# A change to a kernel

A Trainium2 kernel in Tile. Each change is traced through the code before it is run; then its result is given, and at the end why.

## The inputs

The reference program's inputs, by name, type and shape:

~~~text
L0_attn_x: float32 [4, 1024, 256]
L0_attn_wq: float32 [256, 256]
L0_attn_w_down: float32 [256, 128]
L0_attn_wk_up: float32 [128, 256]
L0_attn_wv_up: float32 [128, 256]
L0_attn_wo: float32 [256, 256]
L0_ffn_q_nw: float32 [255, 256]
L0_ffn_q_nb: float32 [255]
L0_ffn_q_w1: float32 [256, 256, 16]
L0_ffn_q_b1: float32 [256, 16]
L0_ffn_q_w2: float32 [256, 16, 256]
L0_ffn_q_b2: float32 [256, 256]
L0_ffn_k_nw: float32 [255, 256]
L0_ffn_k_nb: float32 [255]
L0_ffn_k_w1: float32 [256, 256, 16]
L0_ffn_k_b1: float32 [256, 16]
L0_ffn_k_w2: float32 [256, 16, 256]
L0_ffn_k_b2: float32 [256, 256]
L0_ffn_v_nw: float32 [255, 256]
L0_ffn_v_nb: float32 [255]
L0_ffn_v_w1: float32 [256, 256, 16]
L0_ffn_v_b1: float32 [256, 16]
L0_ffn_v_w2: float32 [256, 16, 256]
L0_ffn_v_b2: float32 [256, 256]
L0_ffn_f_nw: float32 [255, 256]
L0_ffn_f_nb: float32 [255]
L0_ffn_f_w1: float32 [256, 256, 16]
L0_ffn_f_b1: float32 [256, 16]
L0_ffn_f_w2: float32 [256, 16, 256]
L0_ffn_f_b2: float32 [256, 256]
~~~

## The kernel

This version passes the check below. Parts that the changes do not touch are left out, as marked.

~~~python
import math
from contextlib import ExitStack, contextmanager
from itertools import chain, islice
import numpy as np
import concourse.bacc as bacc
import concourse.bass as bass
import concourse.tile as tile
from concourse import mybir
from concourse._compat import with_exitstack
from concourse.bass_utils import run_bass_kernel_spmd
from concourse.bass_types import dram_disjoint_views
from concourse.masks import make_identity, make_upper_triangular
F32 = mybir.dt.float32
BF16 = mybir.dt.bfloat16
I32 = mybir.dt.int32
AF = mybir.ActivationFunctionType
ALU = mybir.AluOpType
AX = mybir.AxisListType
PSUM = bass.MemoryType.PSUM
DRAM = bass.MemoryType.DRAM
P = 128
B, T, E = 4, 1024, 256
NTOK = B * T
NT = NTOK // P
TPB = T // P
KC = E // P
# ... lines 27 to 29 left out
LW = 16
EPB = P // LW
NBLK = LEAVES // EPB
TOP = 5
SUB = EPB - 1
W1W = P + EPB
B2G = 4
B2R = 3 * B2G * EPB
B2S = E // B2G
B2W = NBLK * B2S + E - B2S
NGRP = (NTOK - NBLK) // P + NBLK
GCOL = 64
NSLOT = NGRP * P
FFFS = ("q", "k", "v", "f")
GT = 4
GTOK = GT * P
H = 16
HD = E // H
HPAD = 32
# ... lines 49 to 51 left out
C_JC, C_G, C_B, C_N2, C_EID, C_PID = 0, 32, 96, 128, 256, 257
C_COLS = 258
def bc(ap, axis, n):
    v = ap.unsqueeze(axis)
    shape = list(v.shape)
    shape[axis] = n
    return v.to_broadcast(shape)
@with_exitstack
def macaron_kernel(ctx: ExitStack, tc: tile.TileContext, a: dict, out: bass.AP):
    nc = tc.nc
    const = ctx.enter_context(tc.tile_pool(name="const", bufs=1))
    resid = ctx.enter_context(tc.tile_pool(name="resid", bufs=1))
    dram = ctx.enter_context(tc.tile_pool(name="dram", bufs=1, space=DRAM))
    psum = {}
    @contextmanager
    def banks(pairs, singles, few=0):
        with ExitStack() as es:
            for key, bufs in (("two", pairs), ("big", singles), ("sm", few)):
                if bufs:
                    psum[key] = es.enter_context(
                        tc.tile_pool(name=f"p{key}", bufs=bufs, space=PSUM, reuse_waits="tile")
# ... lines 73 to 85 left out
    def sm(shape):
        return bank("sm", shape)
    xres = resid.tile([P, NT, E], F32, name="xres")
    moments = [resid.tile([P, NT, 2], F32, name=f"moments{i}") for i in range(2)]
    xn = None
    def busy(n):
        pw = big([P, 2 * P])
        for _ in range(2 * n):
# ... lines 94 to 103 left out
    tri = const.tile([P, P], BF16, name="tri")
    make_upper_triangular(nc, tri, 1.0, diag=False)
    ones = const.tile([P, P], BF16, name="ones")
    nc.gpsimd.memset(ones, 1.0)
    cst = const.tile([P, C_COLS], F32, name="cst")
    nc.sync.dma_start(cst, a["cst"])
    pid = cst[:, C_PID : C_PID + 1]
    top = const.tile([P, KC, len(FFFS), NBLK], F32, name="top")
    thr = const.tile([P, 2], F32, name="thr")
    unused = const.tile([P, 1], F32, name="unused")
    identb = const.tile([P, P], BF16, name="identb")
    nc.vector.tensor_copy(identb, ident)
    anc = const.tile([P, 3, NBLK], BF16, name="anc")
    rights = const.tile([P, 3, NBLK], F32, name="rights")
# ... lines 118 to 124 stand in the diff
    with tc.tile_pool(name="nodes", bufs=2) as np_, banks(0, 8):
        nwT = np_.tile([P, KC, len(FFFS), 2 * P], F32, name="nwT", bufs=1)
        nc.vector.memset(thr, 0.0)
        for f, nm in enumerate(FFFS):
            pt = [sm([P, 2 * P]) for _ in range(KC)]
# ... lines 130 to 148 left out
        nc.vector.memset(mod32, 0.0)
        t1 = np_.tile([P, 1], F32, name="t1", bufs=1)
        for q in range(1, 4):
# ... lines 152 to 161 stand in the diff
            for i, v in enumerate((2.0**k - 1.0, -(2.0 ** (TOP - k)), 2.0 ** (k - 1))):
                nc.vector.memset(level[:, i, k - 1 : k], v)
        past = np_.tile([P, TOP], F32, name="past", bufs=1)
        nc.vector.tensor_scalar(past, level[:, 0], mod32, None, ALU.is_le)
# ... lines 166 to 178 left out
        part = np_.tile([P, 3, NBLK], F32, name="part", bufs=1)
# ... lines 180 to 185 left out
        own = np_.tile([P, 3], F32, name="own", bufs=1)
# ... lines 187 to 206 left out
        for r in range(B2G):
            nc.vector.memset(group[:, :, r], float(r))
        nc.vector.tensor_scalar(
            fours,
            group[:NBLK].rearrange("p s r e -> p (s r e)"),
            t1[:NBLK],
# ... lines 213 to 226 stand in the diff
        part = [pool.tile([P, n], BF16, name=f"b2_part{s}", bufs=1) for s in range(3)]
# ... lines 228 to 248 stand in the diff
    def clear(queue, rows):
        n, width = rows.shape
        return queue.dma_start(
            rows.rearrange("(g p) c -> p g c", p=P), bc(zero[:, :width], 1, n // P)
        )
# ... lines 254 to 263 left out
        nc.scalar.activation(s, var, AF.Sqrt, scale=E / (E - 1.0))
# ... lines 265 to 270 left out
    def transposed(pool, src, nm, bufs=None):
        pt = sm([P, KC, P])
        for c in range(KC):
            nc.tensor.transpose(pt[:, c, :], src[:, c * P : (c + 1) * P], ident)
        dst = pool.tile([P, KC, P], F32, name=nm, tag=nm, bufs=bufs)
        nc.scalar.copy(dst, pt)
# ... lines 277 to 284 stand in the diff
        for i in range(0, n, 2):
            w = min(2, n - i)
            pt = sm([P, KC, 2 * P])
            for k in range(w):
                for c in range(KC):
# ... lines 290 to 332 left out
    def tiles_of(pool, n):
        whole = 2.0**23
        ng = pool.tile(list(n.shape), F32, name="ng", tag=f"ng{n.shape[-1]}", bufs=2)
        nc.vector.tensor_scalar(ng, n, 0.0, 1.0 / P, ALU.max, ALU.mult)
        nc.vector.tensor_scalar(ng, ng, 0.5 - 0.5 / P, whole, ALU.add, ALU.add)
        nc.vector.tensor_scalar_add(ng, ng, -whole)
        return ng
    def ends_of(pool, nm, ng, base):
        end = pool.tile([P, NBLK], F32, name=nm, tag=nm)
        onesf = cst[:, C_B + 1 : C_B + 2].to_broadcast([P, NBLK])
        nc.vector.tensor_tensor_scan(end, onesf, ng, base, ALU.mult, ALU.add)
        return end
    def counts(pool, acc, t):
        pc = sm([P, NBLK])
        nc.tensor.matmul(pc, ones, acc[:, t], start=True, stop=True)
# ... lines 348 to 411 stand in the diff
        nc.vector.tensor_copy(gblk[:, :NGRP], gb[:1, :NGRP])
        nc.vector.tensor_copy(gblk[:, NGRP:], end[:1, NBLK - 1 :])
        nc.vector.tensor_scalar(sel, gb[: 3 * NBLK, :], mod32[: 3 * NBLK], None, ALU.is_equal)
# ... lines 415 to 500 stand in the diff
        if f != 3:
            tc.keep_in_program_order(dma)
        return w2
    PART = [(hf, c) for hf in range(LEAVES // P) for c in range(KC)]
    def load_part(pool, f, hf, c, bufs=2):
        raw = pool.tile([P, P, LW], F32, name=f"raw_{FFFS[f]}{hf}{c}", tag="raw", bufs=bufs)
        nc.sync.dma_start(raw, a[f"{FFFS[f]}_w1"][hf * P : (hf + 1) * P, c * P : (c + 1) * P])
        return raw
    def load_raw(pool, f, bufs=2):
        return [load_part(pool, f, *p, bufs) for p in PART[:bufs]]
    def load_b1(pool, f):
        b1 = pool.tile([3 * NBLK, W1W], F32, name=f"b1_{FFFS[f]}", tag="b1", bufs=2)
# ... lines 513 to 535 stand in the diff
        sub = pool.tile([P, KC, SUB * NBLK], F32, name=f"sub_{FFFS[f]}", tag="sub")
        nc.sync.dma_start(sub, below[f].rearrange("p (c n) -> p c n", c=KC))
        for n in (1, 2, 4):
            lo = NBLK * (n - 1)
            nc.gpsimd.tensor_copy(
                w1[:, :, :, P + n - 1 : P + 2 * n - 1],
                sub[:, :, lo : lo + NBLK * n].rearrange("p c (b j) -> p c b j", j=n),
            )
        for k, (hf, c) in enumerate(PART):
            raw = raws.pop(0)
            dst = w1[:, c, hf * nb_half : (hf + 1) * nb_half, :P].rearrange(
                "p b (e l) -> p l b e", l=LW
            )
            for l0 in range(0, LW, 4):
                pw = sm([P, 4, P])
                for l in range(4):
                    nc.tensor.transpose(pw[:, l, :], raw[:, :, l0 + l], ident)
                src = pw.rearrange("p l (b e) -> p l b e", e=EPB)
                if l0 % 8 and on_both:
                    nc.vector.tensor_copy(dst[:, l0 : l0 + 4], src)
                else:
                    nc.scalar.copy(dst[:, l0 : l0 + 4], src)
                if l0 + 4 == LW and k + 1 + len(raws) < len(PART):
                    raws.append(load_part(pool, f, *PART[k + 1 + len(raws)], bufs))
                yield
# ... lines 561 to 594 stand in the diff
            if (g - lo) % REGS == 0:
                n = min(REGS, hi - g)
                _, vals = nc.values_load_multi_w_load_instructions(
                    gblk[:, g : g + n],
                    engines=[mybir.EngineType.PE],
# ... lines 600 to 627 left out
            last = mask.rearrange("p r (a b) -> p r a b", b=2)
# ... lines 629 to 635 left out
            nc.vector.tensor_tensor(
                hm.rearrange("p (e l) -> p e l", l=LW),
                ph[:, :P].rearrange("p (e l) -> p e l", l=LW),
                bc(mask[:, 0], 2, LW),
# ... lines 640 to 648 stand in the diff
            nc.tensor.transpose(pt[:, 0], hm, ident)
            nc.tensor.matmul(
                pt[:B2R, 1],
                mask.rearrange("p r e -> p (r e)"),
                identb,
                start=True,
                stop=True,
            )
# ... lines 657 to 663 stand in the diff
            n = blk.pop(g)
            nc.tensor.matmul(po, hid, w2[:, bass.ds(n, 1), :], start=True, stop=False)
# ... lines 666 to 676 stand in the diff
                    oob_is_err=False,
                )
# ... lines 679 to 694 stand in the diff
                yield
    def load_b2(queue, pool, f):
        b2s = pool.tile([B2R, B2W], BF16, name=f"b2s_{FFFS[f]}", tag="b2s")
        queue.dma_start(b2s, b2i[f])
        return b2s
    def fetch(pool, f, t, slot, bufs=3, tag=None, to=None):
# ... lines 701 to 704 left out
        nc.gpsimd.indirect_dma_start(
            out=y,
            out_offset=None,
# ... lines 708 to 725 left out
        pr = to or pool.tile([P, T], F32, name="pr", tag="pr")
        rs = pool.tile([P, 1], F32, name="rs", tag="rs", bufs=4)
        yield pr, rs
        nc.scalar.activation(pr, ps, AF.Exp, bias=mx, scale=1.0 / math.sqrt(E), accum_out=rs)
    def weigh(pool, vb, t, pr, rs):
        pT = pool.tile([P, TPB, P], F32, name="pT", tag="pT")
        hb = TPB // 2
        for h, copy in enumerate((nc.vector.tensor_copy, nc.scalar.copy)):
            pt = sm([P, hb, P])
            for j in range(hb):
                n0 = (h * hb + j) * P
                nc.tensor.transpose(pt[:, j, :], pr[:, n0 : n0 + P], ident)
            copy(pT[:, h * hb : (h + 1) * hb], pt)
        yield
        po = sm([P, E])
        for j in range(TPB):
# ... lines 742 to 747 stand in the diff
            for g in gens:
                for _ in g:
                    pass
        def stage(es, name, bufs, side="left"):
            return es.enter_context(
# ... lines 753 to 763 stand in the diff
            def hots_of(pool, n):
                oh = pool.tile([P, NT, n * NBLK], BF16, name=f"oh{n}")
                acc = pool.tile([P, NT + 1, n * NBLK], BF16, name=f"acc{n}")
                nc.vector.memset(acc[:, 0], 0.0)
                return oh, acc
            def with_steps(main, *sides):
                side = chain(*sides)
                for _ in main:
                    next(side, None)
                drain(side)
            qs = ExitStack()
            with ExitStack() as ws, banks(0, 8):
                wp = stage(ws, "w", 1)
# ... lines 777 to 791 stand in the diff
                        else:
                            mom = moments[1]
                        scale, shift = [None] * NT, [None] * NT
                        def both(lo, n, tag=""):
                            sc = both_norms(hp, mom[:, lo : lo + n, 1], n, tag)
                            sh = hp.tile([P, n], F32, name="ln_s", tag="ln_s" + tag)
                            nc.vector.scalar_tensor_tensor(
                                sh, mom[:, lo : lo + n, 0], -1.0, sc, ALU.mult, ALU.mult
                            )
                            scale[lo : lo + n] = [sc[:, i : i + 1] for i in range(n)]
                            shift[lo : lo + n] = [sh[:, i : i + 1] for i in range(n)]
                        def norms(k):
# ... lines 804 to 815 stand in the diff
                            elif lo in (0, NT - TPB):
                                n = TPB if lo else NT - TPB
                                both(lo, n, f"_{n}")
                            for t in ts_:
                                if first or t % 2:
                                    nc.scalar.activation(
# ... lines 822 to 825 left out
                                        scale=scale[t],
                                    )
                                else:
                                    nc.vector.tensor_scalar(
                                        x_of(t),
                                        xres[:, t, :],
                                        mom[:, t, 0:1],
                                        scale[t],
# ... lines 834 to 879 stand in the diff
                qTs = [head.tile([P, KC, T], F32, name=f"qT{n}") for n in range(2)]
                kTs = [head.tile([P, KC, T], F32, name=f"kT{n}") for n in range(2)]
                vbs = [head.tile([P, TPB, E], F32, name="vb0")]
                def value(vb, t, i):
                    fetch(None, 2, t, slot[2], to=vb[:, i, :])
                def turned(pool, f, t, dst, bufs=3, tag=None):
                    y = fetch(pool, f, t, slot[f], bufs, tag)
                    yield
                    pt = sm([P, KC, P])
# ... lines 889 to 891 left out
                def coming():
# ... lines 893 to 895 left out
                    for f, b, dst in ((1, 0, kTs), (0, 0, qTs), (1, 1, kTs)):
                        for i in range(TPB):
                            n = slice(i * P, (i + 1) * P)
                            if len(live) > 2:
                                drain(live.pop(0))
# ... lines 901 to 904 left out
                    for g in live:
                        drain(g)
                        yield
                what = tree(2, AF.Relu, w1, w2, b2s)
                with_steps(leaves(*what), coming())
                spare_leaves(*what)
            rs = ExitStack()
            raw, pf, rp = stage(rs, "raw_f", 1), stage(rs, "place_e", 1), stage(rs, "route_f", 2)
            hot_f = hots_of(stage(rs, "hot_f", 1), 1)
            raws = load_raw(raw, 3)
# ... lines 915 to 924 stand in the diff
                def due(step, where):
                    for do, args in plan.pop((step, where), ()):
                        do(*args)
                coming_in = {}
                def begin(kinds, t):
                    b, i = divmod(t, TPB)
                    m, n = b % 2, slice(i * P, (i + 1) * P)
                    for kind in kinds:
# ... lines 933 to 936 left out
                        g = turned(ap, int(kind == "k"), t, to[:, :, n])
                        next(g)
                        coming_in[kind, t] = g
# ... lines 940 to 955 stand in the diff
                for i, (step, where) in enumerate(
                    ((2, 2), (2, 2), (3, 2), (4, 1), (4, 2), (5, 2), (6, 1), (6, 2))
                ):
                    at(step, where, begin, "v", TPB + i)
                for b in range(1, B - 1):
                    for i in range(TPB):
# ... lines 962 to 982 stand in the diff
                    n = GT - 1 if t == NT - 2 else GT if t is not None and t % GT == GT - 1 else 0
                    if n:
                        paths.append(route(rp, (3,), t - n + 1, *hot_f, n))
# ... lines 986 to 993 left out
                for s in range(NT):
                    b, i = divmod(s, TPB)
                    weights = None
                    if s > 2:
                        weights = begin_weights()
                    if s == 4:
                        drain(second)
                    due(s, 0)
                    to = rp.tile([P, T], F32, name="pr", tag="xT") if s in (2, 3) else None
# ... lines 1003 to 1007 left out
                    drain(scores)
                    if s == 3:
                        second = begin_weights()
                        drain(weights)
                        weights, second = second, begin_weights()
                        drain(weights)
                    elif s > 3:
                        drain(weights)
                        routing(s - 1)
                    due(s, 2)
                before = paths[-1]
# ... lines 1019 to 1025 stand in the diff
                drain(before)
            with ExitStack() as fs, banks(0, 8):
                with in_order():
                    wp, more = stage(fs, "w_f", 1, "right"), stage(rs, "raw2_f", 1)
                    raws += [load_part(more, 3, *p) for p in PART[2:]]
                    w1 = wp.tile([P, KC, NBLK, W1W], F32, name="w1_f", tag="w1")
                    build = load_first(raw, 3, w1, raws, False)
                    for g in path:
# ... lines 1034 to 1052 stand in the diff
                with ExitStack() as fs:
                    ep = stage(fs, "end", 3)
                    for c in range(NT // GT):
                        ts_ = slice(c * GT, (c + 1) * GT)
                        drain(arrive(ep, c * GT, (c + 1) * GT, nc.sync))
# ... lines 1058 to 1063 left out
    def arrive(pool, lo, hi, queue, tag="y", bufs=None):
        ts_ = slice(lo, hi)
# ... lines 1066 to 1071 left out
    def attention():
        QB = 4
        QN = QB * P
        MROW, PROW = HD, HD + 1
        with ExitStack() as es:
            es.enter_context(banks(0, 6, 2))
            busy(13)
            wp = es.enter_context(tc.tile_pool(name="aw", bufs=1, reuse_waits="tile"))
            ap = es.enter_context(tc.tile_pool(name="mla", bufs=2, reuse_waits="tile"))
# ... lines 1081 to 1305 left out
            UNIT, LAG = 12, 10
# ... lines 1307 to 1411 left out
    ffn(first=True, last=False)
    attention()
    ffn(first=False, last=True)
def _constants():
    p = np.arange(P, dtype=np.float32)[:, None]
    cst = np.zeros((P, C_COLS), np.float32)
# ... lines 1418 to 1423 left out
    inv = 1.0 / 10000.0 ** (np.arange(0, HD, 2, dtype=np.float32) / HD)
# ... lines 1425 to 1446 left out
~~~

## The check

Each version is built for the chip and then run in the instruction-level simulator with its race detector on. The run must end, and the outputs must be finite and agree with the reference within bounds. A version can fail by a data race, a semaphore race, a deadlock, NaN or inf, wrong values, a read of memory that it has not written, or a refusal by the build. The simulator fills memory that was never written with NaN and refuses most reads of bytes that still belong to an earlier tile. Tile gives a tile its slot at its first write; tiles of one tag take their slots in the order in which the code first writes them, while other ready work may be reordered; a deadlock over slots is found when the kernel is built. The race detector takes semaphore waits and drains, with what follows from them, as order. Queue order serves between TensorE's matmuls and transposes, except in the row-tile case below; on another engine it does not order a compute instruction's write after an earlier compute instruction's read, whatever the distance. It also counts as data races, when nothing orders them, two engines on one PSUM bank and 32-partition quadrant, reads included; two matmuls from different row tiles of one tiling mode into one bank and quadrant; and two Pool instructions in which different Q7 cores both read or both write the same 16 partitions, the cores being counted from each operand's start partition. A wait on an engine's compute instruction covers its earlier compute instructions. Most reads of SBUF or PSUM bytes last written under another tensor's name are refused, padding included.

## Change 1, to the kernel above

~~~diff
--- before.py
+++ after.py
@@ -118,7 +118,9 @@
     sides = const.tile([P, SUB, 2], F32, name="sides")
     fours = const.tile([NBLK, B2R], BF16, name="fours")
     mod32 = const.tile([P, 1], F32, name="mod32")
-    null = const.tile([P, 1], F32, name="null")
+    lanes = const.tile([P, P], BF16, name="lanes")
+    numbers = const.tile([P, GCOL], BF16, name="numbers")
+    starts = const.tile([P, NT], F32, name="starts")
     b1p = [const.tile([3 * NBLK, W1W], BF16, name=f"b1p_{nm}") for nm in FFFS]
     below = [dram.tile([P, KC * SUB * NBLK], F32, name=f"below_{nm}") for nm in FFFS]
     b2i = [dram.tile([B2R, B2W], BF16, name=f"b2i_{nm}") for nm in FFFS]
@@ -152,10 +154,9 @@
             nc.vector.tensor_scalar(t1, pid, 32.0 * q, -32.0, ALU.is_ge, ALU.mult)
             nc.vector.tensor_add(mod32, mod32, t1)
         nc.vector.tensor_add(mod32, mod32, pid)
-        nc.vector.tensor_scalar(
-            null, pid, float(NBLK - 1), -float(NBLK), ALU.is_ge, ALU.mult
-        )
-        nc.vector.tensor_scalar_add(null, null, 1.0)
+        nc.vector.tensor_scalar_mul(lanes, cst[:, C_N2 : C_N2 + P], 0.5)
+        nc.vector.tensor_copy(numbers, cst[:, C_G : C_G + GCOL])
+        nc.vector.tensor_scalar_add(starts, cst[:, C_JC : C_JC + NT], -float(NTOK))
         row = cst[:, C_B : C_B + NBLK]
         level = np_.tile([P, 3, TOP], F32, name="level", bufs=1)
         for k in range(1, TOP + 1):
@@ -213,14 +214,14 @@
             None,
             ALU.is_equal,
         )
-    xs = [dram.tile([NSLOT, E], F32, name=f"xs_{n}") for n in range(2)]
+    rows = [dram.tile([NTOK + P, E], F32, name=f"rows_{n}") for n in "xy"]
     osrt = [dram.tile([NSLOT, E], F32, name=f"os_{nm}") for nm in FFFS[:3]]
-    xs += [xs[0], dram.tile([NSLOT, E + 1], F32, name="xs_f")]
     ytok = dram.tile([NTOK, E], F32, name="ytok")
-    SPARE = (48, 53, 58, NGRP)
-    zero = const.tile([P, E + 1], F32, name="zero")
-    nc.vector.memset(zero[:, :E], 0.0)
-    nc.vector.tensor_scalar_add(zero[:, E:], pid, float(NTOK))
+    SPARE = (0, 48, 53, 58, NGRP)
+    zero = const.tile([P, E], F32, name="zero")
+    nc.vector.memset(zero, 0.0)
+    for r in rows:
+        nc.gpsimd.dma_start(r[NTOK:], zero)
     def split_b2(pool):
         n = NBLK // B2G * E
         rest = pool.tile([P, n], F32, name="b2_rest", bufs=1)
@@ -228,21 +229,20 @@
         none = pool.tile([P, E], BF16, name="b2_none", bufs=1)
         nc.gpsimd.memset(none, 0.0)
         for f, nm in enumerate(FFFS):
-            nc.scalar.dma_start(
+            nc.sync.dma_start(
                 rest[f * NBLK : (f + 1) * NBLK].rearrange("p (q c) -> p q c", c=E),
                 a[f"{nm}_b2"].rearrange("(q p) c -> p q c", p=NBLK),
             )
             for lo in (0, B2W - E):
-                nc.scalar.dma_start(b2i[f][:, lo : lo + E], none[:B2R])
+                nc.gpsimd.dma_start(b2i[f][:, lo : lo + E], none[:B2R])
         for s in range(3):
             nc.gpsimd.tensor_copy(part[s], rest)
             if s < 2:
                 nc.gpsimd.tensor_sub(rest, rest, part[s])
-        for f in range(len(FFFS)):
-            for s in range(3):
+            for f in range(len(FFFS)):
                 for r in range(B2G):
                     p = s * NBLK + r * EPB
-                    nc.scalar.dma_start(
+                    nc.gpsimd.dma_start(
                         b2i[f][p : p + EPB, r * B2S : r * B2S + n],
                         part[s][f * NBLK + r * EPB : f * NBLK + (r + 1) * EPB],
                     )
@@ -277,8 +277,10 @@
         return dst
     def x_of(t):
         return xn[:, t, :E]
-    def row_of(f, t):
-        return xn[:, t, : E + (f == 3)]
+    def keep_rows(queue, f, lo, hi):
+        queue.dma_start(
+            rows[f // 3][lo * P : hi * P].rearrange("(i p) e -> p i e", p=P), xn[:, lo:hi, :]
+        )
     def route(pool, fs, t, oh, acc, n=GT):
         m = len(fs) * NBLK
         xT = pool.tile([P, KC, GTOK], F32, name="xT", tag="xT")[:, :, : n * P]
@@ -348,64 +350,24 @@
         cnt = pool.tile([P, NBLK], F32, name="cnt", tag="cnt")
         nc.vector.tensor_copy(cnt, pc)
         return cnt
-    def ranks(pool, oh, acc, rows, lo, hi, first, skips=(), slot=None):
-        n, ts_ = hi - lo, slice(lo, hi)
-        pr = sm([P, n, NBLK])
-        nc.tensor.matmul(pr, tri, oh[:, ts_, :], start=True, stop=False)
-        nc.tensor.matmul(pr, ones, acc[:, ts_, :], start=False, stop=True)
-        row = pool.tile([P, n, NBLK], F32, name="row", tag="row")
-        nc.vector.tensor_tensor(row, pr, bc(first, 1, n), ALU.add)
-        for start, skip in skips:
-            past = pool.tile([P, n, NBLK], F32, name="past", tag="past")
-            nc.vector.tensor_tensor(past, pr, bc(start, 1, n), ALU.is_ge)
-            nc.vector.tensor_tensor(past, past, bc(skip, 1, n), ALU.mult)
-            nc.vector.tensor_tensor(row, row, past, ALU.add)
-        yield
-        nc.vector.tensor_tensor(row, row, oh[:, ts_, :], ALU.mult)
-        yield
-        sf = pool.tile([P, n], F32, name="sf", tag="sf", bufs=2)
-        nc.vector.tensor_reduce(sf, row, AX.X, ALU.add)
-        if slot is None:
-            rows += [sf[:, k : k + 1] for k in range(n)]
-        else:
-            nc.vector.tensor_copy(slot[:, ts_], sf)
-    def first_row(pool, end, ng):
-        first = pool.tile([P, NBLK], F32, name="first", tag="first")
-        nc.vector.tensor_sub(first, end, ng)
-        nc.vector.tensor_scalar_mul(first, first, float(P))
-        return first
-    def blocks_ended(pool, acc, t, found, last=True, k=0, before=()):
+    def blocks_ended(pool, acc, found):
         n = sm([NBLK, 1])
-        nc.tensor.matmul(n, acc[:, t], ones[:, :1], start=True, stop=True)
-        if k:
-            pc, n = n, pool.tile([NBLK, 1], F32, name=f"nc{k}", tag=f"nc{k}")
-            nc.vector.scalar_tensor_tensor(n, before[0], -float(P), pc, ALU.mult, ALU.add)
+        nc.tensor.matmul(n, acc[:, NT], ones[:, :1], start=True, stop=True)
         ng = tiles_of(pool, n)
-        upto = pool.tile([NBLK, 2], BF16, name=f"upto{k}", tag=f"upto{k}")
-        nc.vector.tensor_copy(upto[:, :1], ng)
-        total = pool.tile([NBLK, 1], F32, name=f"total{k}", tag=f"total{k}")
-        if k:
-            nc.vector.tensor_add(total, ng, before[0])
-        else:
-            nc.vector.tensor_copy(total, ng)
-        nc.vector.tensor_copy(upto[:, 1:], total)
+        upto = pool.tile([NBLK, 1], BF16, name="upto", tag="upto")
+        nc.vector.tensor_copy(upto, ng)
         yield
         pe = sm([NBLK, 1])
-        nc.tensor.matmul(pe, tri[:NBLK, :NBLK], upto[:, :1], start=True, stop=(k == 0))
-        if k:
-            nc.tensor.matmul(pe, ones[:NBLK, :NBLK], before[1], start=False, stop=True)
-        end = pool.tile([NBLK, 1], F32, name=f"endc{k}", tag=f"endc{k}")
+        nc.tensor.matmul(pe, tri[:NBLK, :NBLK], upto, start=True, stop=True)
+        end = pool.tile([NBLK, 1], F32, name="endc", tag="endc")
         nc.vector.tensor_add(end, pe, ng)
         past = pool.tile([NBLK, GCOL], BF16, name="past_g", tag="past_g")
         tiles = cst[:NBLK, C_G : C_G + GCOL]
-        if last:
-            nc.vector.tensor_scalar(past, tiles, end, None, ALU.is_ge)
-        else:
-            nc.vector.tensor_scalar(past, tiles, end, null[:NBLK], ALU.is_ge, ALU.mult)
+        nc.vector.tensor_scalar(past, tiles, end, None, ALU.is_ge)
         yield
         pg = sm([P, GCOL])
         nc.tensor.matmul(pg, ones[:NBLK], past, start=True, stop=True)
-        found += [pg, (total, upto[:, 1:])]
+        found.append(pg)
     def tile_blocks(pool, n, end, gblk, sel, own):
         gb = pool.tile([P, GCOL], F32, name="gb", tag="gb")
         nc.vector.tensor_scalar_min(gb, n, float(NBLK - 1))
@@ -415,86 +377,86 @@
         po = sm([B2R, GCOL])
         nc.tensor.matmul(po, fours, sel[:NBLK], start=True, stop=True)
         nc.vector.tensor_copy(own, po)
-    def place(pool, oh, acc, rows, gblk, sel, own, slot=None):
-        ng = tiles_of(pool, counts(pool, acc, NT))
-        yield
-        end = ends_of(pool, "gend", ng, 0.0)
-        first = first_row(pool, end, ng)
-        yield
-        for h in range(2):
-            lo, hi = h * NT // 2, (h + 1) * NT // 2
-            yield from ranks(pool, oh, acc, rows, lo, hi, first, slot=slot)
+    def placement(pool, oh, acc, pieces, gblk, sel, own, inv, slot=None, ahead=False):
+        parts = {}
+        def part(nm, c, shape, dtype, bufs=2):
+            tag = f"{nm}{c}" if ahead else nm
+            return pool.tile(
+                shape, dtype, name=f"{nm}{c}", tag=tag, bufs=1 if ahead else bufs
+            )
+        def low(c):
+            lo, hi = pieces[c]
+            n, ts_ = hi - lo, slice(lo, hi)
+            pr = sm([P, n, NBLK])
+            nc.tensor.matmul(pr, tri, oh[:, ts_, :], start=True, stop=False)
+            nc.tensor.matmul(pr, ones, acc[:, ts_, :], start=False, stop=True)
+            row = pool.tile([P, n, NBLK], F32, name="row", tag="row")
+            nc.vector.tensor_tensor(row, pr, oh[:, ts_, :], ALU.mult)
             yield
-        found = []
-        yield from blocks_ended(pool, acc, NT, found)
-        yield
-        tile_blocks(pool, found[0], end, gblk, sel, own)
-    RUNS = (0, NT - TPB, NT - GT, NT)
-    def in_runs(pool, oh, acc, rows, gblk, sel, own):
-        ends, full, skips = [], None, []
-        ended, before = None, ()
-        def small(nm, k):
-            return pool.tile([P, NBLK], F32, name=f"{nm}{k}", tag=f"{nm}{k}")
-        def run(k):
-            nonlocal full, ended, before
-            lo, hi = RUNS[k : k + 2]
-            cnt = counts(pool, acc, hi)
-            if k:
-                nc.vector.tensor_sub(cnt, cnt, full)
-            ng = tiles_of(pool, cnt)
-            end = ends_of(pool, f"gend{k}", ng, ends[-1][:, NBLK - 1 :] if k else 0.0)
-            first = small("first", k)
+            rank = pool.tile([P, n], F32, name="rank", tag="rank")
+            nc.vector.tensor_reduce(rank, row, AX.X, ALU.add)
+            whole = 2.0**23
+            past = part("past", c, [P, n], F32)
+            nc.vector.tensor_scalar(past, rank, 1.0 / P, 0.5 / P - 0.5, ALU.mult, ALU.add)
+            nc.vector.tensor_scalar_add(past, past, whole)
+            nc.vector.tensor_scalar_add(past, past, -whole)
+            lane = part("lane", c, [P, n], F32)
+            nc.vector.scalar_tensor_tensor(lane, past, -float(P), rank, ALU.mult, ALU.add)
+            yield
+            in_lane = part("in_lane", c, [P, n, P], BF16, 1)
+            nc.vector.tensor_tensor(in_lane, bc(lanes, 1, n), bc(lane, 2, P), ALU.is_equal)
+            parts[c] = past, lane, in_lane
+            yield
+        def high(c, first, table):
+            lo, hi = pieces[c]
+            n, ts_ = hi - lo, slice(lo, hi)
+            past, lane, in_lane = parts.pop(c)
+            row = pool.tile([P, n, NBLK], F32, name="row", tag="row")
+            nc.vector.tensor_tensor(row, oh[:, ts_, :], bc(first, 1, n), ALU.mult)
+            at = pool.tile([P, n], F32, name="at", tag="at")
+            nc.vector.tensor_reduce(at, row, AX.X, ALU.add)
+            nc.vector.tensor_add(at, at, past)
+            if slot is not None:
+                nc.vector.scalar_tensor_tensor(
+                    slot[:, ts_], at, float(P), lane, ALU.mult, ALU.add
+                )
+            yield
+            tiles = pool.tile([P, n, GCOL], BF16, name="tiles", tag="tiles")
+            nc.vector.tensor_tensor(tiles, bc(numbers, 1, n), bc(at, 2, GCOL), ALU.is_equal)
+            both = pool.tile([P, n, 2, GCOL], BF16, name="both", tag="both", bufs=2 - ahead)
+            nc.scalar.activation(both[:, :, 1], tiles, AF.Copy, scale=pid)
+            yield
+            nc.vector.tensor_tensor(both[:, :, 0], tiles, bc(starts[:, ts_], 2, GCOL), ALU.mult)
+            pi = sm([P, 2, GCOL])
+            for i in range(n):
+                nc.tensor.matmul(
+                    pi, in_lane[:, i, :], both[:, i], start=(i == 0), stop=(i == n - 1)
+                )
+            yield
+            if c:
+                nc.vector.tensor_tensor(table, table, pi[:, 0], ALU.add)
+            else:
+                nc.vector.tensor_scalar_add(table, pi[:, 0], float(NTOK))
+            nc.vector.tensor_tensor(table, table, pi[:, 1], ALU.add)
+            yield
+        def rest(done=0):
+            ng = tiles_of(pool, counts(pool, acc, NT))
+            yield
+            end = ends_of(pool, "gend", ng, 0.0)
+            first = pool.tile([P, NBLK], F32, name="first", tag="first")
             nc.vector.tensor_sub(first, end, ng)
-            nc.vector.tensor_scalar_mul(first, first, float(P))
-            if k:
-                nc.vector.tensor_sub(first, first, full)
-                skip = small("skip", k)
-                nc.vector.tensor_sub(skip, first, firsts[-1])
-                skips.append((full, skip))
-            firsts.append(first)
-            ends.append(end)
-            if k + 2 < len(RUNS):
-                now = small("full", k)
-                nc.vector.tensor_scalar_mul(now, ng, float(P))
-                if k:
-                    nc.vector.tensor_add(now, now, full)
-                full = now
             yield
-            for t in range(lo, hi, NT // 2):
-                for _ in ranks(pool, oh, acc, rows, t, min(t + NT // 2, hi), firsts[0], skips):
-                    pass
-                yield
-            last = k + 2 == len(RUNS)
+            table = pool.tile([P, GCOL], F32, name="table", tag="table")
+            for c in range(len(pieces)):
+                if c >= done:
+                    yield from low(c)
+                yield from high(c, first, table)
+            nc.vector.tensor_copy(inv, table)
             found = []
-            yield from blocks_ended(pool, acc, hi, found, last, k, before)
-            n, before = found
+            yield from blocks_ended(pool, acc, found)
             yield
-            if k:
-                nc.vector.tensor_add(ended, ended, n)
-            else:
-                ended = pool.tile([P, GCOL], F32, name="ended", tag="ended")
-                nc.vector.tensor_copy(ended, n)
-            if last:
-                tile_blocks(pool, ended, end, gblk, sel, own)
-        firsts = []
-        return run
-    def scatter(f, slot, rows, views, *ts, pinned=True):
-        for t in ts:
-            if rows:
-                cast = nc.vector.tensor_copy(slot[:, t : t + 1], rows[t])
-                if pinned:
-                    tc.keep_in_program_order(cast)
-            nc.gpsimd.indirect_dma_start(
-                out=views[t],
-                out_offset=bass.IndirectOffsetOnAxis(ap=slot[:, t : t + 1], axis=0),
-                in_=row_of(f, t),
-                in_offset=None,
-            )
-    def scattering(f, slot, rows, n):
-        views = dram_disjoint_views(xs[f], NT)
-        for t in range(0, NT, n):
-            scatter(f, slot, rows, views, *range(t, min(t + n, NT)))
-            yield
+            tile_blocks(pool, found[0], end, gblk, sel, own)
+        return low, rest
     def load_second(queue, pool, f):
         w2 = pool.tile([P, NBLK, E], F32, name=f"w2_{FFFS[f]}", tag="w2")
         dma = queue.dma_start(w2, a[f"{FFFS[f]}_w2"].rearrange("(b e) l d -> (e l) b d", e=EPB))
@@ -513,23 +475,23 @@
         nb = a[f"{FFFS[f]}_nb"]
         for k in range(3):
             at = slice(k * NBLK, (k + 1) * NBLK)
-            nc.scalar.dma_start(
+            nc.sync.dma_start(
                 b1[at, :P], a[f"{FFFS[f]}_b1"].rearrange("(b e) l -> b (e l)", e=EPB)
             )
             for n in (1, 2, 4):
                 lo = NBLK * n - 1
-                nc.scalar.dma_start(
+                nc.sync.dma_start(
                     b1[at, P + n - 1 : P + 2 * n - 1],
                     nb[lo : lo + NBLK * n].rearrange("(b j) -> b j", j=n),
                 )
-        nc.vector.memset(b1[:, P + SUB :], 0.0)
+        nc.gpsimd.memset(b1[:, P + SUB :], 0.0)
         yield
-        nc.vector.tensor_copy(b1p[f], b1)
+        nc.gpsimd.tensor_copy(b1p[f], b1)
         for k in range(1, 3):
             for q in range(k, 3):
                 one = slice(q * NBLK, (q + 1) * NBLK)
-                nc.vector.tensor_sub(b1[one], b1[one], b1p[f][one])
-                nc.vector.tensor_copy(b1p[f][one], b1[one])
+                nc.gpsimd.tensor_sub(b1[one], b1[one], b1p[f][one])
+                nc.gpsimd.tensor_copy(b1p[f][one], b1[one])
             yield
     def load_first(pool, f, w1, raws, on_both=True, bufs=2):
         nb_half = P // EPB
@@ -561,34 +523,42 @@
     PRE = 4
     REGS = 16
     def spare_leaves(*what):
-        f, gblk = what[1], what[8]
+        f, gblk = what[1], what[9]
         _, (used,) = nc.values_load_multi_w_load_instructions(
             gblk[:, NGRP : NGRP + 1],
             engines=[
                 getattr(mybir.EngineType, e)
-                for e in ("PE", "DVE", "Activation", "SP", *(("Pool",) if f == 3 else ()))
+                for e in ("PE", "DVE", "Activation", "SP", "Pool")
             ],
             min_val=0,
             max_val=NGRP,
             skip_runtime_bounds_check_because="the blocks' tiles are at most 63",
         )
         with ExitStack() as es:
-            for lo, hi in zip(SPARE, SPARE[1:]):
-                es.enter_context(tc.If(used > lo, preferred_fallthrough_block=False))
-                for _ in leaves(*what, lo, hi):
+            for k in range(1, len(SPARE) - 1):
+                es.enter_context(tc.If(used > SPARE[k], preferred_fallthrough_block=False))
+                for _ in leaves(*what, k):
                     pass
-    def leaves(pool, f, w1, w2, b2s, b1p, sel, own, gblk, func, places, lo=0, hi=SPARE[0]):
+    def leaves(pool, f, w1, w2, b2s, b1p, sel, own, inv, gblk, func, places, got, part=0):
+        lo, hi = SPARE[part : part + 2]
         blk, kept = {}, {}
         def load(g):
-            width = xs[f].shape[1]
-            xg = pool.tile([P, width], F32, name="xg", tag="xg", bufs=PRE + 3 * (1 + f // 3))
-            nc.sync.dma_start(xg, xs[f][g * P : (g + 1) * P, :])
+            if g < SPARE[1] + PRE:
+                xg = pool.tile([P, E], F32, name="xg", tag="xg", bufs=PRE + 3 * (1 + f // 3))
+            else:
+                xg = pool.tile([P, E], F32, name="xh", tag="xh", bufs=2 + 4 * (f // 3))
+            nc.gpsimd.indirect_dma_start(
+                out=xg,
+                out_offset=None,
+                in_=rows[f // 3],
+                in_offset=bass.IndirectOffsetOnAxis(ap=inv[:, g : g + 1], axis=0),
+            )
             return xg
         def turn(xg):
             pa = sm([P, KC, P])
             for c in range(KC):
                 nc.tensor.transpose(pa[:, c, :], xg[:, c * P : (c + 1) * P], ident)
-            xT = pool.tile([P, KC, P], F32, name="xgT", tag="xgT", bufs=4)
+            xT = pool.tile([P, KC, P], F32, name="xgT", tag="xgT", bufs=3)
             nc.scalar.copy(xT, pa)
             return xT
         def hidden(g, xg, xT):
@@ -640,9 +610,7 @@
                 ALU.mult,
             )
             if f == 3:
-                tok = pool.tile([P, 1], I32, name="tok", tag="tok", bufs=6)
-                nc.vector.tensor_copy(tok, xg[:, E:])
-                kept[g] = tok, xg
+                kept[g] = xg
             return hm, mask
         def active(g, hm, mask):
             pt = sm([P, 2, P])
@@ -657,7 +625,7 @@
             hid = pool.tile([P, P], F32, name="hid", tag="hid", bufs=3)
             nc.scalar.activation(hid, pt[:, 0], func)
             mT = pool.tile([B2R, P], BF16, name="mT", tag="mT", bufs=3)
-            nc.vector.tensor_scalar(mT, pt[:B2R, 1], own[:, g : g + 1], None, ALU.mult)
+            nc.scalar.activation(mT, pt[:B2R, 1], AF.Copy, scale=own[:, g : g + 1])
             return hid, mT
         def result(g, hid, mT):
             po = sm([P, E])
@@ -666,11 +634,10 @@
             nc.tensor.matmul(po, mT, b2s[:, bass.ds(n * B2S, E)], start=False, stop=True)
             og = pool.tile([P, E], F32, name="og", tag="og", bufs=3)
             if f == 3:
-                tok, xg = kept.pop(g)
-                nc.vector.tensor_tensor(og, po, xg[:, :E], ALU.add)
+                nc.vector.tensor_tensor(og, po, kept.pop(g), ALU.add)
                 nc.gpsimd.indirect_dma_start(
                     out=places[g],
-                    out_offset=bass.IndirectOffsetOnAxis(ap=tok, axis=0),
+                    out_offset=bass.IndirectOffsetOnAxis(ap=inv[:, g : g + 1], axis=0),
                     in_=og,
                     in_offset=None,
                     bounds_check=NTOK - 1,
@@ -679,16 +646,17 @@
             else:
                 nc.scalar.copy(og, po)
                 nc.sync.dma_start(osrt[f][g * P : (g + 1) * P, :], og)
-        rows, turned, hms, hids = {}, {}, {}, {}
+        turned, hms, hids = {}, {}, {}
+        end = hi if part else hi + PRE
         for g in range(lo - PRE, hi + 5):
-            if g + PRE < hi:
-                rows[g + PRE] = load(g + PRE)
+            if g + PRE < end and g + PRE not in got:
+                got[g + PRE] = load(g + PRE)
             if lo <= g - 5:
                 result(g - 5, *hids.pop(g - 5))
             if lo <= g - 2 < hi:
-                hms[g - 2] = hidden(g - 2, rows.pop(g - 2), turned.pop(g - 2))
+                hms[g - 2] = hidden(g - 2, got.pop(g - 2), turned.pop(g - 2))
             if lo <= g < hi:
-                turned[g] = turn(rows[g])
+                turned[g] = turn(got[g])
             if lo <= g - 3 < hi:
                 hids[g - 3] = active(g - 3, *hms.pop(g - 3))
             if g >= lo:
@@ -742,6 +710,7 @@
             nc.tensor.matmul(po, pT[:, j, :], vb[:, j, :], start=(j == 0), stop=(j == TPB - 1))
         nc.vector.reciprocal(rs, rs)
         nc.vector.scalar_tensor_tensor(x_of(t), po, rs, x_of(t), ALU.mult, ALU.add)
+        keep_rows(nc.sync, 3, t, t + 1)
     def ffn(first: bool, last: bool):
         nonlocal xn
         def drain(*gens):
@@ -753,11 +722,12 @@
                 tc.tile_pool(name=name, bufs=bufs, side=side, reuse_waits="tile")
             )
         with ExitStack() as es:
-            xn = stage(es, "xnp", 1).tile([P, NT, E + 1], F32, name="xn")
+            xn = stage(es, "xnp", 1).tile([P, NT, E], F32, name="xn")
             idx = stage(es, "idx", 1)
-            slot, gblk, sel, own = [], [], [], []
+            slot, inv, gblk, sel, own = [], [], [], [], []
             for nm in FFFS:
                 slot.append(idx.tile([P, NT], I32, name=f"slot_{nm}"))
+                inv.append(idx.tile([P, GCOL], I32, name=f"inv_{nm}"))
                 gblk.append(idx.tile([1, GCOL], I32, name=f"gblk_{nm}"))
                 sel.append(idx.tile([3 * NBLK, GCOL], BF16, name=f"sel_{nm}"))
                 own.append(idx.tile([B2R, GCOL], F32, name=f"own_{nm}"))
@@ -777,15 +747,27 @@
                 def w1_of(f):
                     return wp.tile([P, KC, NBLK, W1W], F32, name=f"w1_{FFFS[f]}", tag="w1")
                 def tree(f, func, *weights):
-                    return lp, f, *weights, b1p[f], sel[f], own[f], gblk[f], func, None
+                    return lp, f, *weights, b1p[f], sel[f], own[f], inv[f], gblk[f], func, None, {}
                 with ExitStack() as hs, ExitStack() as rs:
                     hot = hots_of(stage(rs, "hots", 1, "right"), 3)
                     raw = stage(rs, "raw", 1, "right")
-                    def placing(f, rows, slot=None):
+                    def placing(f):
                         at = slice(f * NBLK, (f + 1) * NBLK)
                         oh, acc = (h[:, :, at] for h in hot)
-                        return place(pp, oh, acc, rows, gblk[f], sel[f], own[f], slot)
+                        pieces = [(t, t + TPB) for t in range(0, NT, TPB)]
+                        return placement(
+                            pp, oh, acc, pieces, gblk[f], sel[f], own[f], inv[f], slot[f]
+                        )[1]()
                     with ExitStack() as rt:
+                        if first:
+                            for t in range(0, NT, GT):
+                                nc.sync.dma_start(
+                                    xres[:, t : t + GT, :],
+                                    a["x"][
+                                        t // TPB, (t % TPB) * P : (t % TPB + GT) * P, :
+                                    ].rearrange("(i p) e -> p i e", p=P),
+                                )
+                            split_b2(stage(rt, "b2", 1))
                         hp = stage(rt, "head", 2)
                         if first:
                             mom = hp.tile([P, NT, 2], F32, name="mom", bufs=1)
@@ -804,12 +786,6 @@
                             lo = k * GT
                             ts_ = range(lo, lo + GT)
                             if first:
-                                nc.sync.dma_start(
-                                    xres[:, lo : lo + GT, :],
-                                    a["x"][
-                                        lo // TPB, (lo % TPB) * P : (lo % TPB + GT) * P, :
-                                    ].rearrange("(i p) e -> p i e", p=P),
-                                )
                                 for t in ts_:
                                     rows_moments(hp, mom[:, t, :], xres[:, t, :])
                                 both(lo, GT)
@@ -834,46 +810,33 @@
                                         ALU.subtract,
                                         ALU.mult,
                                     )
+                            keep_rows(nc.scalar, 0, lo, lo + GT)
                         routes(hp, (0, 1, 2), *hot, norms)
-                        if first:
-                            clear(nc.sync, xs[0])
                         w1 = w1_of(0)
-                        ahead = load_raw(raw, 0, 3)
-                        if first:
-                            tc.keep_in_program_order(clear(nc.sync, xs[1]))
-                        build = load_first(raw, 0, w1, ahead, bufs=3)
+                        build = load_first(raw, 0, w1, load_raw(raw, 0))
                     if first:
-                        with ExitStack() as b2:
-                            split_b2(stage(b2, "b2", 1))
-                            for f in range(len(FFFS)):
-                                drain(load_b1(raw, f))
+                        for f in range(len(FFFS)):
+                            drain(load_b1(raw, f))
                     lp = stage(ws, "leaves", 2)
                     pp = stage(hs, "place", 1)
-                    drain(placing(0, None, slot[0]))
-                    drain(scattering(0, slot[0], None, NT))
-                    drain(build)
+                    drain(placing(0), build)
                     w2 = load_second(nc.sync, wp, 0)
                     b2s = load_b2(nc.sync, wp, 0)
                     if first:
-                        tc.keep_in_program_order(clear(nc.sync, osrt[0][SPARE[0] * P :]))
+                        tc.keep_in_program_order(clear(nc.sync, osrt[0][SPARE[1] * P :]))
                     for f in range(2):
                         what = tree(f, AF.Relu, w1, w2, b2s)
-                        ahead = load_raw(raw, f + 1, 3)
-                        rows = []
-                        with_steps(
-                            leaves(*what),
-                            placing(f + 1, rows),
-                            scattering(f + 1, slot[f + 1], rows, 1),
-                        )
+                        ahead = load_raw(raw, f + 1)
+                        with_steps(leaves(*what), placing(f + 1))
                         spare_leaves(*what)
                         if first:
                             tc.keep_in_program_order(
-                                clear(nc.sync, osrt[f + 1][SPARE[0] * P :])
+                                clear(nc.sync, osrt[f + 1][SPARE[1] * P :])
                             )
                         w1 = w1_of(f + 1)
                         w2 = load_second(nc.scalar, wp, f + 1)
                         b2s = load_b2(nc.scalar, wp, f + 1)
-                        drain(load_first(raw, f + 1, w1, ahead, bufs=3))
+                        drain(load_first(raw, f + 1, w1, ahead))
                     tc.no_sync_barrier()
                 early = stage(ws, "early", 2)
                 head = stage(qs, "qk", 1, "right")
@@ -915,10 +878,11 @@
             with in_order(), qs, ExitStack() as ats, banks(2, 4):
                 ap = stage(ats, "attn", 2)
                 vbs.append(ap.tile([P, TPB, E], F32, name="vb1", bufs=1))
-                views = dram_disjoint_views(xs[3], NT)
-                rows_f = []
-                placing = in_runs(pf, *hot_f, rows_f, gblk[3], sel[3], own[3])
-                paths, runs = [], {}
+                pieces = [(0, 8), (8, 16), (16, 24), (24, 28), (28, 32)]
+                low_f, rest_f = placement(
+                    pf, *hot_f, pieces, gblk[3], sel[3], own[3], inv[3], ahead=True
+                )
+                paths, lows = [], {}
                 plan = {}
                 def at(step, where, do, *args):
                     plan.setdefault((step, where), []).append((do, args))
@@ -940,16 +904,10 @@
                 def turn(kinds, t):
                     for kind in kinds:
                         drain(coming_in.pop((kind, t)))
-                def place_run(k, n):
-                    if k not in runs:
-                        runs[k] = placing(k)
-                    drain(islice(runs[k], n))
-                def go(*ts):
-                    scatter(3, slot[3], rows_f, views, *ts, pinned=False)
-                def number():
-                    nc.vector.tensor_scalar_add(xn[:, :, E], cst[:, C_JC : C_JC + NT], pid)
-                def clear_some(k):
-                    clear(nc.scalar, xs[3][k * 8 * P : min((k + 1) * 8 * P, NSLOT)])
+                def place_low(c):
+                    if c not in lows:
+                        lows[c] = low_f(c)
+                    next(lows[c], None)
                 for t in range(TPB, NT):
                     at(t - 3, 1, turn, "q", t)
                     at(t - 5, 1, begin, "q", t)
@@ -962,21 +920,11 @@
                         n, t = b * TPB + max(0, i - 1), (b + 1) * TPB + i
                         at(n, 2, begin, "vk", t)
                         at(n + 1, 2 if i else 1, turn, "k", t)
-                at(5, 2, number)
-                for k in range(8):
-                    at(6 + 2 * k, 0, clear_some, k)
-                at(26, 2, place_run, 0, 1)
-                at(27, 0, place_run, 0, 2)
-                for step in range(27, 30):
-                    t = 8 * (step - 27)
-                    for where, ts in enumerate((range(t, t + 2), range(t + 2, t + 5), range(t + 5, t + 8))):
-                        at(step, where, go, *ts)
-                for step, where in ((28, 0), (28, 1), (29, 0), (29, 1)):
-                    at(step, where, place_run, 0, 1)
-                at(30, 2, place_run, 1, 2)
-                at(30, 2, go, *range(RUNS[1], RUNS[2]))
+                for c, step in ((0, 12), (1, 20), (2, 27)):
+                    for i in range(3):
+                        at(step + i // 2, 1 + i % 2, place_low, c)
                 for where in range(3):
-                    at(31, where, place_run, 1, 1)
+                    at(31, where, place_low, 3)
                 def routing(t):
                     for path in paths:
                         next(path, None)
@@ -1019,7 +967,6 @@
                 weights = begin_weights()
                 next(before)
                 drain(weights)
-                place_run(1, 9)
                 path = route(rp, (3,), NT - 1, *hot_f, 1)
                 for g in (before, path):
                     next(g)
@@ -1034,19 +981,17 @@
                         drain(islice(build, 2))
                     w2 = load_second(nc.scalar, wp, 3)
                     b2s = load_b2(nc.scalar, wp, 3)
-                    place_run(2, 1)
-                    drain(islice(build, 3))
-                    place_run(2, 1)
-                    go(*range(RUNS[2], NT))
-                    for _ in range(3):
-                        place_run(2, 1)
-                        drain(islice(build, 2))
+                    place_low(4)
+                    drain(islice(build, 2))
+                    place_low(4)
+                    place_low(4)
+                    for _ in rest_f(len(pieces)):
+                        drain(islice(build, 1))
                     drain(build)
-                    place_run(2, 9)
                     rs.close()
                     lp = stage(fs, "leaves_f", 2)
                     places = dram_disjoint_views(ytok, NGRP)
-                    what = lp, 3, w1, w2, b2s, b1p[3], sel[3], own[3], gblk[3], AF.Gelu, places
+                    what = lp, 3, w1, w2, b2s, b1p[3], sel[3], own[3], inv[3], gblk[3], AF.Gelu, places, {}
                     drain(leaves(*what))
                 spare_leaves(*what)
             if last:
~~~

### Trace

1. Hunks in order.
- const: `null` goes; `lanes` [128,128] bf16, `numbers` [128,64] bf16, `starts` [128,32] f32 arrive, written from `cst` on VectorE.
- DRAM: `xs` becomes `rows` (2 × [4224,256]); Pool DMAs zero `r[NTOK:]`; `SPARE` gains a leading 0.
- `split_b2`: DMAs move to sync and gpsimd; part stores move inside the `s` loop.
- `keep_rows` stores `xn` tiles into `rows`.
- `ranks`, `first_row` go; `blocks_ended` becomes single-run.
- `place`, `in_runs`, `scatter` become `placement` (`low`, `high`, `rest`): tags past, lane, in_lane, tiles, both, table; PSUM `pr`, `pi`; outputs `slot`, `inv`.
- `load_b1`: DMAs to sync, arithmetic to gpsimd.
- `spare_leaves`, `leaves`: `what[9]`, gathers by `inv`, tags xg/xh, xgT bufs 3, shared `got`.
- `tok` goes; the `ytok` scatter uses `inv`; `mT` moves to ScalarE.
- `weigh` calls `keep_rows(nc.sync, 3, ...)`.
- `ffn`: `xn` width 256, `inv` tiles, early `xres` loads, raw bufs 2, clears of `xs` removed, `place_low` plan.

2. Constants. `top` has NBLK columns and `ancestors` span 3·NBLK ≤ 128 partitions in quadrants, so NBLK = 32. NGRP = 4064//128 + 32 = 63, matching "at most 63". The `cst` values are left out; the removed `number()` used `C_JC + pid` as the token number, so C_JC holds 128·t. `starts` = 128·t − 4096, a multiple of 128 with at most five significant bits, exact in the bf16 `both`. `pid` ≤ 127 is exact too.

3. Index plumbing. The tuple is lp, f, w1, w2, b2s, b1p, sel, own, inv, gblk, so `what[9]` is `gblk`. `rows[0]` is written by `keep_rows(nc.scalar, 0, lo, lo + GT)` for all 32 tiles, `rows[1]` by `weigh` once per tile, and rows 4096..4223 by the zero DMAs. An empty slot has `table` = 4096, a zero row for the gather; the scatter drops it by `bounds_check=NTOK - 1` with `oob_is_err=False`.

4. Slots of xg. Part 0 runs g = −4..52 with `end` = 52. At trip g, `load(g + 4)` comes before `result(g - 5)`, so for f = 3 tiles g−5..g+4 are live: 10, and bufs = 4 + 6 = 10. For f < 3, `turn(g)` is the last reader of tile g, so g..g+4 is 5 and bufs = 7. Tiles 48..51 are loaded outside the `tc.If` and popped inside it; how the builder releases them is not in the printed lines.

5. Slots of xh. Part 1 loads only tile 52; parts 2 and 3 load 53..57 and 58..62. With f = 3, five tiles fit in six slots. With f < 3 and bufs 2, load 55 needs tile 53 free; its only readers are the transposes of `turn(53)`, which do not wait for load 55, so no cycle forms.

6. Operands. `mT` now reads `pt[:B2R, 1]` on ScalarE like `hid`, so one engine reads that bank. `pi` is [128,2,64] f32, 512 bytes in one bank, `start` on i = 0; each `table` add takes one PSUM input. No Pool instruction touches PSUM. The gathers sit on gpsimd, where indirect DMA belongs.

7. Pool work in `load_b1`. `tensor_copy(b1p[f], b1)` starts at partition 0, so core 2 reads `b1` partitions 32..47; `tensor_sub(b1[one], ...)` starts at 32, so core 0 reads and writes them. The sub reads `b1p[f][one]`, which the copy wrote, so it carries a data wait, and that wait covers the earlier memset. Against Pool instructions on other tiles (the next f's memset over partitions 0..95, the copies in `load_first`) no data link is printed; a core conflict there depends on waits the builder may add. It stays possible only.

8. `low` calls. `low` yields three times and sets `parts[c]` before the third. `place_low` is called three times for each c: 0 at steps 12–13, 1 at 20–21, 2 at 27–28, 3 at step 31, and 4 in the last stage. `rest_f(5)` skips `low` and pops all five. The latest tile of c = 0 is routed from step 8, of c = 1 from 16, of c = 2 from 24.

9. Does `past` equal floor(rank/128)? `tri` has `diag=False`, so `rank` starts at 0 in each block. The lines are `tensor_scalar(past, rank, 1.0 / P, 0.5 / P - 0.5, mult, add)`, then `+whole`, then `-whole`, with `whole = 2.0**23` and `past` an F32 tile.
- rank 200: 1.5625 − 0.4961 = 1.066; plus 2^23 rounds to 2^23 + 1; past = 1, lane = 72.
- rank 100: 0.285; rounds to 2^23; past = 0.
- rank 40: −0.184; the sum lies below 2^23, where fp32 spacing is 0.5; nearest is 2^23; past = 0.
- rank 31: −0.254; nearer to 2^23 − 0.5 than to 2^23; past = −0.5.
- rank 0: −0.496; 8388607.504 rounds to 8388607.5; past = −0.5.
`tiles_of` avoids this: its offset is +0.496 after a `max` with 0, so its sum never falls below 2^23. In `low`, ranks 0..31 of every block get past = −0.5.

10. Following −0.5. `lane` = −0.5·(−128) + rank = rank + 64. `at` = first − 0.5. `slot` = at·128 + lane = first·128 + rank, which is still right. But `tiles = is_equal(numbers, at)` matches no integer, so both halves of `both` are 0 for such a token and `pi` gets nothing. `inv` keeps 4096 in lanes 0..31 of each block's first tile. Every non-empty block loses min(count, 32) tokens, up to 1024 per tree.

11. Trees q, k, v. Those lanes gather the zero row; `og` is finite and stored to `osrt[f][g*P:(g+1)*P]`, and `fetch` reads it by the correct `slot`. The values are wrong but finite, so the run goes on through softmax.

12. Tree f. The scatter into `places[g]` uses `inv`; index 4096 exceeds the bound and is skipped. The `ytok` rows of the lost tokens get no write. No printed line clears `ytok`: the `clear` calls cover only the `osrt` tails. The body of `arrive` is left out; the scatter is the only printed writer of `ytok`, which holds the block's result with `kept.pop(g)` added, and `arrive` takes whole tile ranges. A fresh DRAM tile belongs to no earlier tile, so these rows hold the simulator's NaN fill when the first `ffn` result is brought back.

13. Space. `placement` with `ahead` adds 8 KiB of in_lane plus about 4 KiB; the b2 pool (8 + 12 + 0.5 KiB) now lives beside `head`; raw drops one 8 KiB buffer. The total cannot be formed from the printed lines.

14. Weighing. The rounding fault of step 9 holds on every schedule and any input. It gives wrong finite q, k, v first, which only the final comparison would see, and then unwritten `ytok` rows, whose NaN is met earlier, when the first `ffn` result is brought back. The Pool core conflict, the tiles crossing `tc.If` and the space are possible only and rank below. The version should build, run to the end of the first `ffn`, and fail on NaN from `ytok`.

Verdict before the run: it produces NaN or inf (chance of passing: 2 in 100).

### Result

The version produced NaN or inf.

~~~text
NonfiniteError: ytok_261 has 32768 nan elements, 100%
~~~

## Trying a fix

Step 9 found it: ranks 0 to 31 give past = -0.5, and step 12 leaves their ytok rows unwritten. The 32768 NaN elements, 100%, are P * E, likely one 128-token tile: an early tile spread over 32 blocks can hold only such ranks. The repair tried here is to keep the sum from falling below whole.

~~~diff
--- before.py
+++ after.py
@@ -399,5 +399,5 @@
             past = part("past", c, [P, n], F32)
             nc.vector.tensor_scalar(past, rank, 1.0 / P, 0.5 / P - 0.5, ALU.mult, ALU.add)
-            nc.vector.tensor_scalar_add(past, past, whole)
+            nc.vector.tensor_scalar(past, past, 0.0, whole, ALU.max, ALU.add)
             nc.vector.tensor_scalar_add(past, past, -whole)
             lane = part("lane", c, [P, n], F32)
~~~

With the clamp, ranks 0 to 63 give exactly 0 before whole is added, and larger ranks round as before, so past is the floor for every rank. Each token then enters inv once and every ytok row is written. No tile, bank or instruction is added. What the NaN may have hidden remains: the Pool core conflict of step 7 around load_b1, and the tiles carried across tc.If. These keep the forecast moderate. Chance of passing: 66 in 100.

The patched version passed the check.

The run confirms, in the simulator and not on a chip, that the clamp cures the fault: the NaN is gone and the outputs agree with the reference. It gives up no overlap and no part of the change. The doubts kept in the forecast, the Pool work in `load_b1` and the tiles across `tc.If`, raised no failure, though neither was tested alone. No other printed place needs mending: `tiles_of` already clamps at 0.

## Why change 1 failed

The rule that decides the case is fp32 spacing, applied to `low`: adding and subtracting `whole = 2.0**23` is sure to round to an integer only while the sum stays at or above 2^23. Just below it the spacing is 0.5. Before the change `ranks` formed the row without this rounding, and `tiles_of` was protected by its `max` with 0 and its positive offset.

A chip would be harmed (not run): the Trainium skill, "VectorE: DVE Perf Modes", gives fp32 compute, so the same tokens would be dropped and unwritten `ytok` rows read.

The trace in hindsight. Step 9 decided it, and steps 10 and 12 carried it to `ytok`; the rank arithmetic recounts correctly. Step 2 rests on `ancestors`, a name that no printed line holds; in the printed code `b1p` and `sel` have the 3·NBLK partitions. NBLK = 32 fits these and "at most 63". Step 2 inferred the `cst` values, and steps 4, 8 and 12 rested on left-out lines (tile release, `route`, `arrive`). The message does not say which `ffn` call failed; the first is likely. The patched version keeps the Pool work in `load_b1`, the tiles crossing `tc.If` and the same pools, so those doubts close for the build and the simulator.

To carry over. Where a change rounds to an integer by adding and subtracting 2^23 in fp32, run the smallest input by hand. A negative offset can take the sum below 2^23, where spacing is 0.5; the result may then be a half, which an `is_equal` against integers never matches.
